# A change to a kernel

A Trainium2 kernel in raw Bass. Each change is traced through the code before it is run; then its result is given, and at the end why.

## The inputs

From the reference program:

~~~python
kernel_name = 'mk_decoder_postln_d1_seqx_r4_b80d73'
~~~

The reference program's inputs, by name, type and shape:

~~~text
x: float32 [2, 1024, 256]
ctx_1024: float32 [2, 64, 256]
mask_BxS2_ik0: int32 [2, 64]
L0_attn_qkv_w: float32 [768, 256]
L0_attn_qkv_b: float32 [768]
L0_attn_out_w: float32 [256, 256]
L0_attn_out_b: float32 [256]
L0_xattn_Wq: float32 [256, 256]
L0_xattn_Wk: float32 [256, 256]
L0_xattn_Wv: float32 [256, 256]
L0_xattn_Wo: float32 [256, 256]
L0_ffn_router_w: float32 [256, 16]
L0_ffn_router_b: float32 [16]
L0_ffn_w1: float32 [16, 256, 512]
L0_ffn_b1: float32 [16, 512]
L0_ffn_w2: float32 [16, 512, 256]
L0_ffn_b2: float32 [16, 256]
~~~

## The kernel

This version passes the check below. Parts that the changes do not touch are left out, as marked.

~~~python
from contextlib import ExitStack
import concourse.bass as bass
from concourse import mybir
from concourse.alu_op_type import AluOpType as ALU
F32 = mybir.dt.float32
F32R = mybir.dt.float32r
I32 = mybir.dt.int32
U32 = mybir.dt.uint32
ACT = mybir.ActivationFunctionType
AX = mybir.AxisListType
ds = bass.ds
P = 128
B, S, D = 2, 1024, 256
KD = D // P
NT = B * S // P
TPB = S // P
HEADS, DK, SK = 16, 16, 64
HPC = P // DK
PAIRS = HEADS // 2
VW = DK + 1
LG = PAIRS * 2 * VW
E, K, I = 16, 4, 512
KI = I // P
CAP = B * S
SLOT = 256
RW = D + 16
TOKENS = B * S
LEAST = (TOKENS * K) // SLOT
PAIRS_LEAST = LEAST // 2
PAIRS_MOST = (LEAST + E) // 2
NSTEP = 2 * PAIRS_MOST
SUM_BANKS = 5
EPS = 1e-5
NEG = -10000.0
HIDDEN = NEG * 4.0
POOL_SETUP = 23
TABLE_STEPS = 17
KEEP_OK, VO_OK, SETUP_DVE = 2, 13, 15
RAMP = 3
BIAS = 2
def done(t):
    return t + 1 + BIAS
def freed(t):
    return t + 1
def upto(t, ahead):
    return min(t + ahead, NT - 1) if isinstance(t, int) else t + ahead
def pipeline(eng, n, stages, ramp=None, ramp_steps=0):
    depth = max(skew for skew, _ in stages)
    first = depth + depth % 2 + 2
    pairs = (n - first) // 2
    def static(t):
        for skew, fn in ramp if t < ramp_steps else stages:
            if 0 <= t - skew < n:
                fn(t - skew, (t - skew) % 2, (t - skew) // 2)
    for t in range(first):
        static(t)
    if pairs > 0:
        with eng.Fori(first // 2, first // 2 + pairs) as i:
            for q in range(2):
                for skew, fn in stages:
                    par = (q - skew) % 2
                    half = (q - skew - par) // 2
                    fn(i * 2 + (q - skew), par, i + half)
    for t in range(first + 2 * max(pairs, 0), n + depth):
        static(t)
def pipeline_upto(eng, more, stages):
    depth = max(skew for skew, _ in stages)
    first = depth + depth % 2 + 2
    for t in range(first):
# ... lines 70 to 83 left out
def decoder_layer(nc, x, ctx, mask, qkv_w, qkv_b, out_w, out_b, wq, wk, wv, wo,
                  router_w, router_b, w1, b1, w2, b2, out):
    xg_dram = nc.dram_tensor("expert_rows", [E * CAP + SLOT, RW], F32, kind="Internal").ap()
    sum_dram = nc.dram_tensor("expert_sum", [TOKENS + SLOT, D], F32, kind="Internal").ap()
# ... lines 88 to 91 left out
    with ExitStack() as stack:
        names = []
        def sem(name):
            return stack.enter_context(nc.semaphore(name))
        def count(name):
            s = sem(name)
            names.append(s)
            return s
        def sb(name, shape, dt=F32, where=stack):
            return where.enter_context(nc.sbuf_tensor(name, shape, dt))
        ps = stack.enter_context(nc.psum_tensor("ps", [P, 8, 512], F32))
# ... lines 103 to 128 left out
        def sbe(name, shape, dt=F32):
            return sb(name, shape, dt, early)
        a_h, a_l = sbe("a_h", [P, KD, D], F32R), sbe("a_l", [P, KD, D], F32R)
        wvo_h, wvo_l = sbe("wvo_h", [P, KD, D], F32R), sbe("wvo_l", [P, KD, D], F32R)
# ... lines 133 to 158 left out
        sT_h, sT_l = sbe("sT_h", [P, 2, KD, 2, P], F32R), sbe("sT_l", [P, 2, KD, 2, P], F32R)
        q_h, q_l = sbe("q_h", [P, KD, 2, P], F32R), sbe("q_l", [P, KD, 2, P], F32R)
        prob = sbe("prob", [P, 2, S])
        pT_h, pT_l = sbe("pT_h", [P, TPB, P], F32R), sbe("pT_l", [P, TPB, P], F32R)
        cq = sbe("cq", [P, 2, KD, P])
        cpT = sbe("cpT", [P, PAIRS, P])
        nmax = sbe("nmax", [P, 2])
# ... lines 166 to 192 left out
        def sbs(name, shape, dt=F32):
            return sb(name, shape, dt, setup)
# ... lines 195 to 208 left out
        def sbl(name, shape, dt=F32):
            return sb(name, shape, dt, late)
# ... lines 211 to 251 left out
        vh = count("vh"); vl = count("vl"); xres = count("xres"); xTh = count("xTh"); xTl = count("xTl")
        q_ps = count("q_ps"); qh = count("qh"); ql = count("ql"); s_ps = count("s_ps")
        mx = count("mx"); mxs = count("mxs"); ex = count("ex"); tp = count("tp"); pth = count("pth"); ptl = count("ptl")
# ... lines 255 to 279 left out
        st_o = sem("st_o")
        def mm3(pe, o, ah, al, bh, bl, first, last):
            pe.matmul(o, ah, bh, start=first, stop=False)
            pe.matmul(o, ah, bl, start=False, stop=False)
            return pe.matmul(o, al, bh, start=False, stop=last)
# ... lines 285 to 287 left out
        def _(sp):
# ... lines 289 to 295 left out
            def load_x(t, p, k):
                sp.wait_ge(xT_ps, freed(t))
                sp.wait_ge(xres, freed(t))
                sp.dma_start(x_in[:, p], x_rows[ds(t * 2 * P, 2 * P), :].rearrange("(a p) d -> p a d", p=P)).then_inc(ld_x[p], 16)
            pipeline(sp, NT // 2, [(0, load_x)])
# ... lines 301 to 338 left out
        def _(pool):
# ... lines 340 to 378 left out
            def residual(t, p, k):
                if isinstance(t, int) and t == 0:
                    pool.wait_ge(c_dve, VO_OK)
                pool.wait_ge(ld_x[p], 16 * k + 16)
                pool.tensor_tensor(x_all[:, ds(t * 2, 2), :], x_in[:, p], vo[:].unsqueeze(1).broadcast_to([P, 2, D]), ALU.add).then_inc(xres, 1)
            pipeline(pool, NT // 2, [(0, residual)])
            pool.wait_ge(c_dve, SETUP_DVE)
            kv = 0
            def kv_step(ins, kv):
                ins.then_inc(kv_ok, 1)
                pool.wait_ge(kv_ok, kv + 1)
                return kv + 1
# ... lines 391 to 399 left out
            def root(t, p, k):
                pool.wait_ge(var, done(t))
                pool.tensor_tensor(rstd[:, p:p + 1], ve[:, p:p + 1], mhalf[:], ALU.pow).then_inc(rst, 1)
            def keep_x1(t, p, k):
                pool.wait_ge(x1, done(t))
                pool.tensor_copy(x_all[:, ds(t, 1), :], xs[:, ds(p, 1), :]).then_inc(x1k, 1)
            pipeline(pool, NT, [(0, root), (0, keep_x1)])
            def causal(t, p, k):
                if isinstance(t, int) and t < B:
                    pool.wait_ge(first_ok, t + 1)
                    pool.affine_select(prob[:, p].rearrange("p (h k) -> p h k", k=SK), prob[:, p].rearrange("p (h k) -> p h k", k=SK),
                                       [[0, HEADS], [-1, SK]], ALU.is_ge, HIDDEN, base=0, channel_multiplier=1).then_inc(causal_ok, 1)
            def root2(t, p, k):
                pool.wait_ge(cvar, done(t))
                pool.tensor_tensor(rstd[:, p:p + 1], ve[:, p:p + 1], mhalf[:], ALU.pow).then_inc(crst, 1)
            def dispatch(t, p, k):
                pool.wait_ge(lidx, done(t))
                pool.wait_ge(dest, done(t))
                pool.wait_ge(lw, done(t))
                pool.wait_ge(xdc, done(t))
                pool.sem_inc(passed, 1)
                for r in range(K):
                    pool.indirect_dma_start(
                        out=xg_dram, out_offset=bass.IndirectOffsetOnAxis(ap=idx[:, p, r:r + 1], axis=0),
                        in_=xd[:, p, r], in_offset=None).then_inc(sc_dma[p][r], 16)
            pool.wait_ge(ld_zero, 16 * (E * CAP // (4 * SLOT) + 2))
            pipeline(pool, NT, [(1, causal), (3, root2), (6, dispatch)])
            def split_w2(t, p, k):
                pool.wait_ge(w2h, done(t))
                pool.wait_ge(yps, freed(t))
                pool.tensor_tensor(w2_l[:, p], w2f[:, p], f(w2_h[:, p]), ALU.subtract).then_inc(w2l, 1)
            def results(t, p, k):
                pool.wait_ge(yok, done(t))
                pool.wait_ge(hmrow, done(t))
                if isinstance(t, int) and t == 0:
                    pool.wait_ge(ld_sum, 16 * (NT // 2))
                else:
                    for c in range(2):
                        pool.wait_ge(st_y[1 - p][c], 16 * k + 16 * p)
# ... lines 439 to 452 left out
        def _(pe):
            def turn(bank, w):
                for kc in range(KD):
                    for ko in range(KD):
                        mm = pe.transpose(ps[:, bank, kc * D + ko * P:kc * D + (ko + 1) * P],
                                          w[:, ko, kc * P:(kc + 1) * P], ident[:])
                mm.then_inc(c_pe, 1)
# ... lines 460 to 502 left out
            pe.wait_ge(c_pool, POOL_SETUP)
            def turn_x(t, p, k):
                pe.wait_ge(ld_x[p], 16 * k + 16)
                pe.wait_ge(sTl, freed(t))
                for kc in range(KD):
                    for a in range(2):
                        mm = pe.transpose(ps[:, p, (kc * 2 + a) * P:(kc * 2 + a + 1) * P], x_in[:, p, a, kc * P:(kc + 1) * P], ident[:])
                mm.then_inc(xT_ps, 1)
            def values(t, p, k):
                pe.wait_ge(sTl, done(t))
                pe.wait_ge(sTh, done(t))
                pe.wait_ge(vl, freed(t))
                for a in range(2):
                    for kc in range(KD):
                        mm = mm3(pe, ps[:, 2 + p, a * D:(a + 1) * D], sT_h[:, p, kc, a], sT_l[:, p, kc, a],
                                 wvo_h[:, kc], wvo_l[:, kc], kc == 0, kc == KD - 1)
                mm.then_inc(v_ps, 1)
            pipeline(pe, NT // 2, [(0, turn_x), (1, values)])
            pe.wait_ge(vl, done(NT // 2 - 1))
            pe.wait_ge(vh, done(NT // 2 - 1))
            pe.wait_ge(xTl, done(NT // 2 - 1))
            def query(t, p, k):
                if p:
                    return
                pe.wait_ge(ql, freed(k) + 1)
                for jc in range(KD):
                    for ic in range(KD):
                        mm = mm3(pe, ps[:, 6, jc * 2 * P:(jc + 1) * 2 * P],
                                 a_h[:, ic, jc * P:(jc + 1) * P], a_l[:, ic, jc * P:(jc + 1) * P],
                                 xT_h[:, ic, ds(t * P, 2 * P)], xT_l[:, ic, ds(t * P, 2 * P)], ic == 0, ic == KD - 1)
                mm.then_inc(q_ps, 1)
            def scores(t, p, k):
                pe.wait_ge(ql, done(k))
                pe.wait_ge(qh, done(k))
                pe.wait_ge(ex, freed(t))
                b = t // TPB
                for jc in range(KD):
                    for kh in range(2):
                        mm = mm3(pe, ps[:, 2 * p + kh, :], q_h[:, jc, p], q_l[:, jc, p],
                                 xT_h[:, jc, ds(b * S + kh * 512, 512)], xT_l[:, jc, ds(b * S + kh * 512, 512)],
                                 jc == 0, jc == KD - 1)
                mm.then_inc(s_ps, 1)
            def turn_p(t, p, k):
                pe.wait_ge(ex, done(t))
                pe.wait_ge(ptl, freed(t) + 1)
                for kt in range(TPB):
                    mm = pe.transpose(ps[:, 4 + kt // 4, (kt % 4) * P:(kt % 4 + 1) * P],
                                      prob[:, p, kt * P:(kt + 1) * P], ident[:])
                mm.then_inc(tp, 1)
            def attend(t, p, k):
                pe.wait_ge(ptl, done(t))
                pe.wait_ge(pth, done(t))
                pe.wait_ge(x1c, freed(t) + 1)
                b = t // TPB
                for kt in range(TPB):
                    mm = mm3(pe, ps[:, 7, 0:D], pT_h[:, kt], pT_l[:, kt],
                             v_h[:, ds(b * TPB + kt, 1), :].rearrange("p a d -> p (a d)"),
                             v_l[:, ds(b * TPB + kt, 1), :].rearrange("p a d -> p (a d)"), kt == 0, kt == TPB - 1)
                mm.then_inc(o_ps, 1)
            def turn_x1(t, p, k):
                pe.wait_ge(x1, done(t))
                for kc in range(KD):
                    mm = pe.transpose(ps[:, 7, D + kc * P:D + (kc + 1) * P], xs[:, p, kc * P:(kc + 1) * P], ident[:])
                mm.then_inc(t1, 1)
            def cquery(t, p, k):
                if not (isinstance(t, int) and t == 0):
                    cquery_of(t, p, k)
            def cquery_of(t, p, k):
                pe.wait_ge(cqc, freed(t) + 1)
                if not (isinstance(t, int) and t < 4):
                    pe.wait_ge(x2t, done(t - 4))
                for oc in range(KD):
                    for ic in range(KD):
                        mm = pe.matmul(ps[:, 4, oc * P:(oc + 1) * P], wqT[:, ic, oc * P:(oc + 1) * P],
                                       x1T[:, ic, ds(p * S + k * P, P)], start=ic == 0, stop=ic == KD - 1)
                mm.then_inc(cq_ps, 1)
            def cscores(t, p, k):
                if not (isinstance(t, int) and t == 0):
                    cscores_of(t, p, k)
            def cscores_of(t, p, k):
                pe.wait_ge(cqc, done(t))
                if isinstance(t, int) and 0 < t <= B:
                    pe.wait_ge(first_ok, t)
                else:
                    pe.wait_ge(csub, freed(t) + 1)
                for hc in range(KD):
                    pe.matmul(ps[:, hc], cq[:, p, hc], kb[:, p * KD + hc].rearrange("p h k -> p (h k)"), start=True, stop=False)
                    mm = pe.matmul(ps[:, hc], ones_r[0:1], hide_r[:, p].rearrange("p h k -> p (h k)"), start=False, stop=True)
                mm.then_inc(cs_ps, 1)
            def cturn_p(t, p, k):
                pe.wait_ge(cex, done(t))
                pe.wait_ge(cpc, freed(t) + 1)
                for g in range(PAIRS):
                    mm = pe.transpose(ps[:, 2 + g // 4, (g % 4) * P:(g % 4 + 1) * P],
                                      prob[:, p, g * P:(g + 1) * P], ident[:])
                mm.then_inc(ctp, 1)
            def cattend(t, p, k):
                pe.wait_ge(cpc, done(t))
                pe.wait_ge(co, freed(t) + 1)
                if not (isinstance(t, int) and t < 3):
                    pe.wait_ge(lgb, done(t - 3))
                for g in range(PAIRS):
                    mm = pe.matmul(ps[:, 5, g * 2 * VW:(g + 1) * 2 * VW], cpT[:, g], vb[:, p, g], start=True, stop=True)
                mm.then_inc(co_ps, 1)
            def turn_o(t, p, k):
                pe.wait_ge(co, done(t))
                pe.wait_ge(coc, freed(t) + 1)
                for kc in range(KD):
                    mm = pe.transpose(ps[:, 6, kc * P:(kc + 1) * P], octx[:, p, kc * P:(kc + 1) * P], ident[:])
                mm.then_inc(cot, 1)
            def project(t, p, k):
                pe.wait_ge(coc, done(t))
                pe.wait_ge(cres, freed(t) + 1)
                if not (isinstance(t, int) and t < 4):
                    pe.wait_ge(lcar, done(t - 4))
                for kc in range(KD):
                    mm = pe.matmul(ps[:, 7, 0:D], oT[:, kc], woT[:, kc], start=kc == 0, stop=kc == KD - 1)
                mm.then_inc(cy, 1)
            def turn_x2(t, p, k):
                pe.wait_ge(x2, done(t))
                pe.wait_ge(x2t, freed(t) + 1)
                pe.wait_ge(cqc, done(upto(t, 3)))
                for kc in range(KD):
                    mm = pe.transpose(ps[:, 4, D + kc * P:D + (kc + 1) * P], xs[:, p, kc * P:(kc + 1) * P], ident[:])
                mm.then_inc(t2, 1)
            def logits(t, p, k):
                pe.wait_ge(x2t, done(t))
                pe.wait_ge(lgb, freed(t) + 1)
                pe.wait_ge(co, done(upto(t, 1)))
                for kc in range(KD):
                    mm = pe.matmul(ps[:, 5, LG:LG + E], x2T[:, p, kc], rw[:, kc], start=kc == 0, stop=kc == KD - 1)
                mm.then_inc(lg_ps, 1)
            def positions(t, p, k):
                pe.wait_ge(lmk, done(t))
                pe.wait_ge(lcar, freed(t) + 1)
                pe.wait_ge(cres, done(upto(t, 2)))
                pe.matmul(ps[:, 7, D:D + E], tri_r[:], mk[:, p], start=True, stop=True)
                pe.matmul(ps[:, 7, D + E:D + 2 * E], ones_r[:], mk[:, p], start=True, stop=True).then_inc(pos_ps, 1)
            def last_turn_x1(t, p, k):
                if isinstance(t, int) and t == NT - 1:
                    pe.wait_ge(kv_ok, B * (KD + 4))
                    pe.wait_ge(mask_ok, 4 + B)
                    cquery_of(0, 0, 0)
                    cscores_of(0, 0, 0)
                turn_x1(t, p, k)
            pipeline(pe, NT, [(2, turn_p), (1, scores), (3, last_turn_x1), (0, query), (2, attend)])
            pe.wait_ge(x1c, done(NT - 1))
            pipeline(pe, NT, [(1, cscores), (3, turn_o), (4, turn_x2), (2, cturn_p), (6, positions), (3, project),
                              (0, cquery), (4, logits), (2, cattend)])
            pe.wait_ge(lcar, done(NT - 1))
            pe.wait_ge(csub, done(NT - 1))
            pe.wait_ge(cpc, done(NT - 1))
            pe.wait_ge(cqc, done(NT - 1))
            pe.wait_ge(lgb, done(NT - 1))
            pe.wait_ge(x2t, done(NT - 1))
            pe.wait_ge(ld_b2, 16)
            pe.wait_ge(lsh, done(NT - 1))
            for g in range(NT // 4):
                if g >= 2:
                    pe.wait_ge(sh_act, g - 1)
                for t in range(4 * g, 4 * g + 4):
# ... lines 664 to 677 left out
            def turn_g(t, p, k):
                pe.wait_ge(f_x[p], 16 * k + 16)
                pe.wait_ge(gtl, freed(t))
                for c in range(2):
                    for kc in range(KD):
                        mm = pe.transpose(ps[:, p, kc * SLOT + c * P:kc * SLOT + (c + 1) * P],
                                          xg[:, p, c, kc * P:(kc + 1) * P], ident[:])
                mm.then_inc(gt, 1)
            def up(t, p, k):
                pe.wait_ge(gtl, done(t))
                pe.wait_ge(gth, done(t))
                pe.wait_ge(w1l, done(t))
                pe.wait_ge(gel, freed(t))
                for j in range(KI):
                    for kc in range(KD):
                        mm = mm3(pe, ps[:, 2 + 2 * p + j // 2, (j % 2) * SLOT:(j % 2 + 1) * SLOT],
                                 w1_h[:, p, kc, j::KI], w1_l[:, p, kc, j::KI], gT_h[:, p, kc], gT_l[:, p, kc],
                                 kc == 0, kc == KD - 1)
                mm.then_inc(hps, 1)
            def down(t, p, k):
                pe.wait_ge(hl, done(t))
                pe.wait_ge(hh, done(t))
                pe.wait_ge(w2l, done(t))
                pe.wait_ge(yok, freed(t))
                for c in range(2):
                    for j in range(KI):
                        mm = mm3(pe, ps[:, 6 + p, c * D:(c + 1) * D], h_h[:, p, j, c * P:(c + 1) * P],
                                 h_l[:, p, j, c * P:(c + 1) * P], w2_h[:, p, j], w2_l[:, p, j], j == 0, j == KI - 1)
                mm.then_inc(yps, 1)
# ... lines 707 to 709 left out
        def _(act):
# ... lines 711 to 721 left out
            act.activation(a_h[:].rearrange("p k c -> p (k c)"), ps[:, 6], ACT.Copy).then_inc(c_act, 1)
            act.wait_ge(c_mm, 2)
            act.activation(wvo_h[:].rearrange("p k c -> p (k c)"), ps[:, 7], ACT.Copy).then_inc(c_act, 1)
            act.wait_ge(c_pe, 2)
            act.activation(wqT[:].rearrange("p k c -> p (k c)"), ps[:, 1], ACT.Copy).then_inc(c_act, 1)
            act.wait_ge(c_pe, 5)
            act.activation(woT[:].rearrange("p k c -> p (k c)"), ps[:, 4], ACT.Copy).then_inc(c_act, 1)
            def x_high(t, p, k):
                act.wait_ge(xT_ps, done(t))
                act.wait_ge(v_ps, freed(t))
                act.activation(sT_h[:, p].rearrange("p k a c -> p (k a c)"), ps[:, p], ACT.Copy).then_inc(sTh, 1)
                act.activation(xT_h[:, :, ds(t * 2 * P, 2 * P)], ps[:, p].rearrange("p (k c) -> p k c", k=KD), ACT.Copy).then_inc(xTh, 1)
            def v_high(t, p, k):
                act.wait_ge(v_ps, done(t))
                act.activation(v_h[:, ds(t * 2, 2), :].rearrange("p a d -> p (a d)"), ps[:, 2 + p], ACT.Copy).then_inc(vh, 1)
            pipeline(act, NT // 2, [(0, x_high), (1, v_high)])
            def q_high(t, p, k):
                if p:
                    return
                act.wait_ge(q_ps, done(k))
                act.wait_ge(s_ps, freed(t) + 1)
                for jc in range(KD):
                    ins = act.activation(q_h[:, jc].rearrange("p a c -> p (a c)"), ps[:, 6, jc * 2 * P:(jc + 1) * 2 * P], ACT.Identity,
                                         bias=u[:, jc:jc + 1])
                ins.then_inc(qh, 1)
            def p_high(t, p, k):
                act.wait_ge(tp, done(t))
                act.wait_ge(o_ps, freed(t) + 1)
                act.activation(pT_h[:].rearrange("p k c -> p (k c)"), ps[:, 4:6].rearrange("p b c -> p (b c)"),
                               ACT.Copy).then_inc(pth, 1)
            def exps(t, p, k):
                act.wait_ge(mxs, done(t))
                act.wait_ge(s_ps, done(t))
                act.wait_ge(tp, freed(t))
                act.wait_ge(ri, freed(t))
                act.activation(prob[:, p], ps[:, 2 * p:2 * p + 2].rearrange("p b c -> p (b c)"), ACT.Exp,
                               bias=nmaxs[:, p:p + 1], scale=1.0 / 16.0, accum_out=rsum[:, p:p + 1]).then_inc(ex, 1)
            def x1_turned(t, p, k):
                act.wait_ge(t1, done(t))
                act.activation(x1T[:, :, ds(t * P, P)], ps[:, 7, D:2 * D].rearrange("p (k c) -> p k c", c=P),
                               ACT.Copy).then_inc(x1c, 1)
            def q_out(t, p, k):
                if not (isinstance(t, int) and t == 0):
                    q_copy(t, p, k)
            def q_copy(t, p, k):
                act.wait_ge(cq_ps, done(t))
                act.wait_ge(cs_ps, freed(t))
                act.activation(cq[:, p].rearrange("p k c -> p (k c)"), ps[:, 4, 0:D], ACT.Copy).then_inc(cqc, 1)
            def last_x1_turned(t, p, k):
                if isinstance(t, int) and t == NT - 1:
                    q_copy(0, 0, 0)
                x1_turned(t, p, k)
            pipeline(act, NT, [(2, p_high), (3, last_x1_turned), (0, q_high), (1, exps)])
            def p_out(t, p, k):
                act.wait_ge(ctp, done(t))
                act.wait_ge(co_ps, freed(t) + 1)
                act.activation(cpT[:].rearrange("p k c -> p (k c)"), ps[:, 2:4].rearrange("p b c -> p (b c)"),
                               ACT.Copy).then_inc(cpc, 1)
            def o_out(t, p, k):
                act.wait_ge(cot, done(t))
                act.wait_ge(cy, freed(t) + 1)
                act.activation(oT[:].rearrange("p k c -> p (k c)"), ps[:, 6, 0:D], ACT.Copy).then_inc(coc, 1)
            def cexps(t, p, k):
                act.wait_ge(csub, done(t))
                act.activation(prob[:, p], prob[:, p], ACT.Exp, scale=0.25).then_inc(cex, 1)
            def x2_turned(t, p, k):
                act.wait_ge(t2, done(t))
                act.wait_ge(lg_ps, freed(t))
                act.activation(x2T[:, p].rearrange("p k c -> p (k c)"), ps[:, 4, D:2 * D], ACT.Copy).then_inc(x2t, 1)
            def keep_x2(t, p, k):
                act.wait_ge(x2, done(t))
                act.activation(x_all[:, ds(p * TPB + k, 1), :], xs[:, ds(p, 1), :], ACT.Copy).then_inc(x2k, 1)
            def pack(t, p, k):
                act.wait_ge(x2k, done(t))
                if not (isinstance(t, int) and t < 2):
                    for r in range(K):
                        act.wait_ge(sc_dma[p][r], 16 * k)
                act.sem_inc(passed, 1)
                act.activation(xd[:, p, :, 0:D], x_all[:, ds(p * TPB + k, 1), :].broadcast_to([P, K, D]), ACT.Copy).then_inc(xdc, 1)
            def rexps(t, p, k):
                act.wait_ge(lmx, done(t))
                act.activation(lexp[:, p], lg[:, p], ACT.Exp, bias=lmax[:, p:p + 1], accum_out=lsum[:, p:p + 1]).then_inc(lex, 1)
            pipeline(act, NT, [(3, o_out), (4, x2_turned), (2, p_out), (1, cexps), (0, q_out), (5, pack), (4, keep_x2), (4, rexps)],
                     ramp=[(3, o_out), (4, x2_turned), (2, p_out), (0, q_out), (1, cexps), (5, pack), (4, keep_x2), (4, rexps)], ramp_steps=RAMP)
            for g in range(NT // 4):
                act.wait_ge(sh_pe, g + 1)
# ... lines 808 to 811 left out
            def y_out(t, p, k):
                act.wait_ge(yps, done(t))
                act.wait_ge(hmon, done(t))
                if not (isinstance(t, int) and t < 2):
                    for c in range(2):
                        act.wait_ge(st_y[p][c], 16 * k)
                act.sem_inc(passed, 1)
                for c in range(2):
                    ins = act.activation(yb[:, p, c], ps[:, 6 + p, c * D:(c + 1) * D], ACT.Copy, scale=home_on[:, p, c, 1:2])
                ins.then_inc(yok, 1)
            def g_high(t, p, k):
                act.wait_ge(gt, done(t))
                act.wait_ge(hps, freed(t))
                act.activation(gT_h[:, p].rearrange("p k c -> p (k c)"), ps[:, p], ACT.Copy).then_inc(gth, 1)
            def gelus(t, p, k):
                act.wait_ge(hps, done(t))
                act.wait_ge(f_b1[p], 16 * k + 16)
                act.wait_ge(hl, freed(t))
                act.wait_ge(hh, freed(t))
                for j in range(KI):
                    ins = act.activation(hf[:, p, j], ps[:, 2 + 2 * p + j // 2, (j % 2) * SLOT:(j % 2 + 1) * SLOT],
                                         ACT.Gelu, bias=b1f[:, p, j:j + 1])
                ins.then_inc(gel, 1)
            def h_high(t, p, k):
                act.wait_ge(gel, done(t))
                act.wait_ge(yps, freed(t))
                act.activation(h_h[:, p], hf[:, p], ACT.Copy).then_inc(hh, 1)
# ... lines 839 to 847 left out
        def _(dve):
            n = [0]
            def step(ins):
                n[0] += 1
                ins.then_inc(c_dve, 1)
            def low(o, src, hi):
                step(dve.tensor_tensor(o, src, f(hi), ALU.subtract))
# ... lines 855 to 880 left out
            dve.wait_ge(c_mm, 5)
            step(dve.tensor_copy(v_sb[:].rearrange("p b d -> p (b d)"), ps[:, 2]))
            assert n[0] == SETUP_DVE, n[0]
            dve.wait_ge(c_pool, POOL_SETUP)
            def x_low(t, p, k):
                dve.wait_ge(xTh, done(t))
                dve.wait_ge(v_ps, freed(t))
                dve.tensor_tensor(sT_l[:, p].rearrange("p k a c -> p (k a c)"), ps[:, p], f(sT_h[:, p].rearrange("p k a c -> p (k a c)")),
                                  ALU.subtract).then_inc(sTl, 1)
                dve.wait_ge(sTl, done(t))
                dve.tensor_copy(xT_l[:, :, ds(t * 2 * P, 2 * P)], f(sT_l[:, p].rearrange("p k a c -> p k (a c)"))).then_inc(xTl, 1)
            def v_low(t, p, k):
                dve.wait_ge(vh, done(t))
                dve.tensor_tensor(v_l[:, ds(t * 2, 2), :].rearrange("p a d -> p (a d)"), ps[:, 2 + p],
                                  f(v_h[:, ds(t * 2, 2), :].rearrange("p a d -> p (a d)")), ALU.subtract).then_inc(vl, 1)
            pipeline(dve, NT // 2, [(0, x_low), (1, v_low)])
            def norm(t, p, src, dst, s_in, s_bn, s_ag, s_var, s_rst, s_out):
                dve.wait_ge(s_in, done(t))
                dve.bn_stats(bn[:, p], src).then_inc(s_bn, 1)
                dve.wait_ge(s_bn, done(t))
                dve.sem_inc(passed, 1)
                dve.bn_aggr(mv[:, p], bn[:, p]).then_inc(s_ag, 1)
                dve.wait_ge(s_ag, done(t))
                dve.tensor_scalar(ve[:, p:p + 1], mv[:, p, 1:2], EPS, None, ALU.add).then_inc(s_var, 1)
                dve.wait_ge(s_rst, done(t))
                dve.tensor_scalar(dst, src, mv[:, p, 0:1], rstd[:, p:p + 1], ALU.subtract, ALU.mult).then_inc(s_out, 1)
            dve.wait_ge(xres, done(NT // 2 - 1))
            def row_max(t, p, k):
                dve.wait_ge(s_ps, done(t))
                dve.wait_ge(ex, freed(t))
                dve.tensor_reduce(nmax[:, p:p + 1], ps[:, 2 * p:2 * p + 2].rearrange("p b c -> p (b c)"), AX.X, ALU.max).then_inc(mx, 1)
                dve.wait_ge(mx, done(t))
                dve.tensor_scalar(nmaxs[:, p:p + 1], nmax[:, p:p + 1], -1.0 / 16.0, None, ALU.mult).then_inc(mxs, 1)
            def q_low(t, p, k):
                if p:
                    return
                dve.wait_ge(qh, done(k))
                dve.wait_ge(s_ps, freed(t) + 1)
                for jc in range(KD):
                    ins = dve.scalar_tensor_tensor(q_l[:, jc].rearrange("p a c -> p (a c)"), ps[:, 6, jc * 2 * P:(jc + 1) * 2 * P], u[:, jc:jc + 1],
                                                   f(q_h[:, jc].rearrange("p a c -> p (a c)")), ALU.add, ALU.subtract)
                ins.then_inc(ql, 1)
            def p_low(t, p, k):
                dve.wait_ge(pth, done(t))
                dve.wait_ge(o_ps, freed(t) + 1)
                dve.tensor_tensor(pT_l[:].rearrange(flat), ps[:, 4:6].rearrange("p b c -> p (b c)"), f(pT_h[:].rearrange(flat)),
                                  ALU.subtract).then_inc(ptl, 1)
            def finish(t, p, k):
                dve.wait_ge(ex, done(t))
                dve.reciprocal(rinv[:, p:p + 1], rsum[:, p:p + 1]).then_inc(ri, 1)
                dve.wait_ge(ri, done(t))
                dve.wait_ge(o_ps, done(t))
                dve.scalar_tensor_tensor(yres[:, p], ps[:, 7, 0:D], rinv[:, p:p + 1],
                                         x_all[:, ds(t, 1), :].rearrange("p a d -> p (a d)"), ALU.mult, ALU.add).then_inc(res, 1)
                dve.wait_ge(t1, freed(t))
                dve.wait_ge(x1k, freed(t))
                norm(t, p, yres[:, p], xs[:, p], res, bns, bna, var, rst, x1)
            pipeline(dve, NT, [(3, finish), (2, p_low), (1, row_max), (0, q_low)])
            heads = "p (h k) -> p h k"
            def scored(t, p):
                if isinstance(t, int) and t < B:
                    return prob[:, p].rearrange(heads, k=SK)
                return ps[:, 0:2].rearrange("p b (h k) -> p (b h) k", k=SK)
            def head_max(t, p, k):
                dve.wait_ge(cs_ps, done(t))
                if isinstance(t, int) and t < B:
                    dve.tensor_copy(prob[:, p], ps[:, 0:2].rearrange("p b c -> p (b c)")).then_inc(first_ok, 1)
                    dve.wait_ge(causal_ok, t + 1)
                dve.tensor_reduce(hmax[:, p], scored(t, p), AX.X, ALU.max).then_inc(cmx, 1)
            def sub_max(t, p, k):
                dve.wait_ge(cmx, done(t))
                dve.wait_ge(ctp, freed(t))
                dve.tensor_tensor(prob[:, p].rearrange(heads, k=SK), scored(t, p),
                                  hmax[:, p].unsqueeze(2).broadcast_to([P, HEADS, SK]), ALU.subtract).then_inc(csub, 1)
            pv = ps[:, 5, 0:PAIRS * 2 * VW].rearrange("p (h c) -> p h c", c=VW)
            def head_inv(t, p, k):
                dve.wait_ge(co_ps, done(t))
                dve.reciprocal(hinv[:, p].unsqueeze(2), pv[:, :, DK:VW]).then_inc(cinv, 1)
            def head_norm(t, p, k):
                dve.wait_ge(cinv, done(t))
                dve.wait_ge(cot, freed(t))
                dve.tensor_tensor(octx[:, p].rearrange("p (h d) -> p h d", d=DK), pv[:, :, 0:DK],
                                  hinv[:, p].unsqueeze(2).broadcast_to([P, HEADS, DK]), ALU.mult).then_inc(co, 1)
            def residual2(t, p, k):
                dve.wait_ge(cy, done(t))
                dve.tensor_tensor(yres[:, p], ps[:, 7, 0:D],
                                  x_all[:, ds(p * TPB + k, 1), :].rearrange("p a d -> p (a d)"), ALU.add).then_inc(cres, 1)
            def stats2(t, p, k):
                dve.wait_ge(cres, done(t))
                dve.bn_stats(bn[:, p], yres[:, p]).then_inc(cbns, 1)
            def aggr2(t, p, k):
                dve.wait_ge(cbns, done(t))
                dve.sem_inc(passed, 1)
                dve.bn_aggr(mv[:, p], bn[:, p]).then_inc(cbna, 1)
            def var2(t, p, k):
                dve.wait_ge(cbna, done(t))
                dve.tensor_scalar(ve[:, p:p + 1], mv[:, p, 1:2], EPS, None, ALU.add).then_inc(cvar, 1)
            def norm2(t, p, k):
                dve.wait_ge(crst, done(t))
                dve.wait_ge(t2, freed(t))
                dve.wait_ge(x2k, freed(t))
                dve.tensor_scalar(xs[:, p], yres[:, p], mv[:, p, 0:1], rstd[:, p:p + 1], ALU.subtract, ALU.mult).then_inc(x2, 1)
            def logits_out(t, p, k):
                dve.wait_ge(lg_ps, done(t))
                dve.wait_ge(co_ps, done(upto(t, 2)))
                dve.tensor_tensor(lg[:, p], ps[:, 5, LG:LG + E], rb[:], ALU.add).then_inc(lgb, 1)
            def logits_max(t, p, k):
                dve.wait_ge(lgb, done(t))
                dve.tensor_reduce(lmax[:, p:p + 1], lg[:, p], AX.X, ALU.max, negate=True).then_inc(lmx, 1)
            def router_inv(t, p, k):
                dve.wait_ge(lex, done(t))
                dve.reciprocal(linv[:, p:p + 1], lsum[:, p:p + 1]).then_inc(lin, 1)
            def router_probs(t, p, k):
                dve.wait_ge(lin, done(t))
                dve.tensor_scalar(rp[:, p], lexp[:, p], linv[:, p:p + 1], None, ALU.mult).then_inc(lpr, 1)
            def largest(t, p, k):
                dve.wait_ge(lpr, done(t))
                dve.sem_inc(passed, 1)
                dve.max(mx8[:, p], rp[:, p]).then_inc(l8, 1)
            def chosen(t, p, k):
                dve.wait_ge(l8, done(t))
                dve.sem_inc(passed, 1)
                dve.max_index(ix8[:, p], mx8[:, p], rp[:, p]).then_inc(li8, 1)
                dve.tensor_reduce(wsum[:, p:p + 1], mx8[:, p, 0:K], AX.X, ALU.add).then_inc(lws, 1)
            def chosen_float(t, p, k):
                dve.wait_ge(li8, done(t))
                dve.tensor_copy(ixf[:, p], ix8[:, p, 0:K]).then_inc(lif, 1)
                dve.wait_ge(lws, done(t))
                dve.reciprocal(winv[:, p:p + 1], wsum[:, p:p + 1]).then_inc(lwi, 1)
            def one_hot(t, p, k):
                dve.wait_ge(lif, done(t))
                dve.tensor_tensor(oh[:, p], iota16[:].unsqueeze(1).broadcast_to([P, K, E]),
                                  ixf[:, p].unsqueeze(2).broadcast_to([P, K, E]), ALU.is_equal).then_inc(loh, 1)
            def chosen_mask(t, p, k):
                dve.wait_ge(loh, done(t))
                dve.wait_ge(pos_ps, freed(t))
                with nc.allow_low_precision(reason="a sum of zeros and at most a one is exact"):
                    dve.tensor_reduce(mk[:, p], oh[:, p].rearrange("p r e -> p e r"), AX.X, ALU.add).then_inc(lmk, 1)
            def all_shares(t, p, k):
                dve.wait_ge(lmk, done(t))
                dve.scalar_tensor_tensor(shares[:, ds(p * TPB + k, 1), :].rearrange("p a e -> p (a e)"), rp[:, p], winv[:, p:p + 1],
                                         f(mk[:, p]), ALU.mult, ALU.mult).then_inc(lsh, 1)
            def rows_of(t, p, k):
                dve.wait_ge(pos_ps, done(t))
                dve.wait_ge(cy, done(upto(t, 3)))
                dve.wait_ge(lcar, freed(t) + 1)
                dve.tensor_tensor(pos[:, p], ps[:, 7, D:D + E], carry[:], ALU.add).then_inc(lpos, 1)
            def next_rows(t, p, k):
                dve.wait_ge(pos_ps, done(t))
                dve.tensor_tensor(carry[:], ps[:, 7, D + E:D + 2 * E], carry[:], ALU.add).then_inc(lcar, 1)
            def pick_rows(t, p, k):
                dve.wait_ge(lpos, done(t))
                dve.tensor_tensor(ohp[:, p], oh[:, p], pos[:, p].unsqueeze(1).broadcast_to([P, K, E]), ALU.mult).then_inc(lohp, 1)
            def slots(t, p, k):
                dve.wait_ge(lohp, done(t))
                dve.tensor_reduce(slotf[:, p], ohp[:, p], AX.X, ALU.add).then_inc(lsl, 1)
            def indices(t, p, k):
                dve.wait_ge(lsl, done(t))
                for r in range(K):
                    if not (isinstance(t, int) and t < 2):
                        dve.wait_ge(sc_dma[p][r], 16 * k)
                dve.tensor_copy(idx[:, p], slotf[:, p]).then_inc(lidx, 1)
                dve.tensor_scalar(xd[:, p, :, D], xd[:, p, :, D], float(P), None, ALU.add).then_inc(dest, 1)
                dve.wait_ge(lwi, done(t))
                dve.tensor_scalar(xd[:, p, :, D + 1], mx8[:, p, 0:K], winv[:, p:p + 1], None, ALU.mult).then_inc(lw, 1)
# ... lines 1046 to 1050 left out
            def tstep(ins):
                m[0] += 1
                ins.then_inc(tb_dve, 1)
                dve.wait_ge(tb_dve, m[0])
            NB = CAP // SLOT
# ... lines 1056 to 1083 left out
            def split_w1(t, p, k):
                dve.wait_ge(f_w1[p], 16 * k + 16)
                dve.wait_ge(hps, freed(t))
                dve.tensor_copy(w1_h[:, p], w1f[:, p]).then_inc(w1h, 1)
                dve.wait_ge(w1h, done(t))
                dve.tensor_tensor(w1_l[:, p], w1f[:, p], f(w1_h[:, p]), ALU.subtract).then_inc(w1l, 1)
            def w2_high(t, p, k):
                dve.wait_ge(f_w2[p], 16 * k + 16)
                dve.wait_ge(yps, freed(t))
                dve.tensor_copy(w2_h[:, p], w2f[:, p]).then_inc(w2h, 1)
            def home_in(t, p, k):
                dve.wait_ge(f_x[p], 16 * k + 16)
                dve.wait_ge(hmon, freed(t))
                dve.tensor_copy(home[:, p], xg[:, p, :, D:D + 2]).then_inc(hm, 1)
            def home_further(t, p, k):
                dve.wait_ge(hm, done(t))
                dve.wait_ge(hmrow, freed(t))
                dve.wait_ge(yok, freed(t))
                dve.tensor_copy(home_on[:, p], home[:, p]).then_inc(hmon, 1)
            def g_low(t, p, k):
                dve.wait_ge(gth, done(t))
                dve.wait_ge(hps, freed(t))
                dve.tensor_tensor(gT_l[:, p].rearrange(flat), ps[:, p], f(gT_h[:, p].rearrange(flat)), ALU.subtract).then_inc(gtl, 1)
            def h_low(t, p, k):
                dve.wait_ge(hh, done(t))
                dve.wait_ge(yps, freed(t))
                dve.tensor_tensor(h_l[:, p], hf[:, p], f(h_h[:, p]), ALU.subtract).then_inc(hl, 1)
            def home_rows(t, p, k):
                dve.wait_ge(hmon, done(t))
                if not (isinstance(t, int) and t < 2):
                    for c in range(2):
                        dve.wait_ge(st_y[p][c], 16 * k)
                dve.tensor_copy(home_row[:, p], home_on[:, p, :, 0]).then_inc(hmrow, 1)
# ... lines 1117 to 1119 left out
            def shifts(m):
                dve.wait_ge(erst, m + 1)
                if m >= 2:
                    dve.wait_ge(eo, 2 * m - 2)
                dve.scalar_tensor_tensor(shift[:, m % 2], tmv[:, m % 2, :, 0], -1.0, trstd[:, m % 2], ALU.mult, ALU.mult).then_inc(shift_ok, 1)
# ... lines 1125 to 1140 left out
_INS = ['x', 'ctx_1024', 'mask_BxS2_ik0', 'L0_attn_qkv_w', 'L0_attn_qkv_b', 'L0_attn_out_w', 'L0_attn_out_b',
        'L0_xattn_Wq', 'L0_xattn_Wk', 'L0_xattn_Wv', 'L0_xattn_Wo', 'L0_ffn_router_w', 'L0_ffn_router_b',
        'L0_ffn_w1', 'L0_ffn_b1', 'L0_ffn_w2', 'L0_ffn_b2']
def kernel(**inputs):
# ... lines 1145 to 1149 left out
    for name in _INS:
        a = np.ascontiguousarray(inputs[name])
        arrays[f"in_{name}"] = a
        args.append(nc.dram_tensor(f"in_{name}", a.shape, mybir.dt.from_np(a.dtype), kind="ExternalInput").ap())
    args.append(nc.dram_tensor("out", (B, S, D), F32, kind="ExternalOutput").ap())
# ... lines 1155 to 1158 left out
~~~

## The check

Each version is built for the chip and then run in the instruction-level simulator with its race detector on. The run must end, and the outputs must be finite and agree with the reference within bounds. A version can fail by a data race, a semaphore race, a deadlock, NaN or inf, wrong values, a read of memory that it has not written, or a refusal by the build. The simulator fills memory that was never written with NaN and refuses most reads of bytes that still belong to an earlier tile.

## Change 1, to the kernel above

~~~diff
--- before.py
+++ after.py
@@ -44,6 +44,8 @@
     return t + 1
 def upto(t, ahead):
     return min(t + ahead, NT - 1) if isinstance(t, int) else t + ahead
+def score_bank(t, p):
+    return 4 if isinstance(t, int) and t == 0 else 2 * p
 def pipeline(eng, n, stages, ramp=None, ramp_steps=0):
     depth = max(skew for skew, _ in stages)
     first = depth + depth % 2 + 2
@@ -517,13 +519,10 @@
                         mm = mm3(pe, ps[:, 2 + p, a * D:(a + 1) * D], sT_h[:, p, kc, a], sT_l[:, p, kc, a],
                                  wvo_h[:, kc], wvo_l[:, kc], kc == 0, kc == KD - 1)
                 mm.then_inc(v_ps, 1)
-            pipeline(pe, NT // 2, [(0, turn_x), (1, values)])
-            pe.wait_ge(vl, done(NT // 2 - 1))
-            pe.wait_ge(vh, done(NT // 2 - 1))
-            pe.wait_ge(xTl, done(NT // 2 - 1))
             def query(t, p, k):
-                if p:
-                    return
+                if not p and not (isinstance(t, int) and t == 0):
+                    query_of(t, p, k)
+            def query_of(t, p, k):
                 pe.wait_ge(ql, freed(k) + 1)
                 for jc in range(KD):
                     for ic in range(KD):
@@ -532,16 +531,32 @@
                                  xT_h[:, ic, ds(t * P, 2 * P)], xT_l[:, ic, ds(t * P, 2 * P)], ic == 0, ic == KD - 1)
                 mm.then_inc(q_ps, 1)
             def scores(t, p, k):
+                if not (isinstance(t, int) and t == 0):
+                    scores_of(t, p, k)
+            def scores_of(t, p, k):
                 pe.wait_ge(ql, done(k))
                 pe.wait_ge(qh, done(k))
                 pe.wait_ge(ex, freed(t))
                 b = t // TPB
                 for jc in range(KD):
                     for kh in range(2):
-                        mm = mm3(pe, ps[:, 2 * p + kh, :], q_h[:, jc, p], q_l[:, jc, p],
+                        mm = mm3(pe, ps[:, score_bank(t, p) + kh, :], q_h[:, jc, p], q_l[:, jc, p],
                                  xT_h[:, jc, ds(b * S + kh * 512, 512)], xT_l[:, jc, ds(b * S + kh * 512, 512)],
                                  jc == 0, jc == KD - 1)
                 mm.then_inc(s_ps, 1)
+            def values_and_first(t, p, k):
+                last = isinstance(t, int) and t == NT // 2 - 1
+                if last:
+                    pe.wait_ge(xTh, done(TPB // 2 - 1))
+                    pe.wait_ge(xTl, done(TPB // 2 - 1))
+                    query_of(0, 0, 0)
+                values(t, p, k)
+                if last:
+                    scores_of(0, 0, 0)
+            pipeline(pe, NT // 2, [(0, turn_x), (1, values_and_first)])
+            pe.wait_ge(vl, done(NT // 2 - 1))
+            pe.wait_ge(vh, done(NT // 2 - 1))
+            pe.wait_ge(xTl, done(NT // 2 - 1))
             def turn_p(t, p, k):
                 pe.wait_ge(ex, done(t))
                 pe.wait_ge(ptl, freed(t) + 1)
@@ -645,7 +660,8 @@
                     cquery_of(0, 0, 0)
                     cscores_of(0, 0, 0)
                 turn_x1(t, p, k)
-            pipeline(pe, NT, [(2, turn_p), (1, scores), (3, last_turn_x1), (0, query), (2, attend)])
+            pipeline(pe, NT, [(2, turn_p), (1, scores), (3, last_turn_x1), (0, query), (2, attend)],
+                     ramp=[(1, scores), (2, turn_p), (3, last_turn_x1), (0, query), (2, attend)], ramp_steps=3)
             pe.wait_ge(x1c, done(NT - 1))
             pipeline(pe, NT, [(1, cscores), (3, turn_o), (4, turn_x2), (2, cturn_p), (6, positions), (3, project),
                               (0, cquery), (4, logits), (2, cattend)])
@@ -734,16 +750,21 @@
             def v_high(t, p, k):
                 act.wait_ge(v_ps, done(t))
                 act.activation(v_h[:, ds(t * 2, 2), :].rearrange("p a d -> p (a d)"), ps[:, 2 + p], ACT.Copy).then_inc(vh, 1)
-            pipeline(act, NT // 2, [(0, x_high), (1, v_high)])
             def q_high(t, p, k):
-                if p:
-                    return
+                if not p and not (isinstance(t, int) and t == 0):
+                    q_high_of(t, p, k)
+            def q_high_of(t, p, k):
                 act.wait_ge(q_ps, done(k))
                 act.wait_ge(s_ps, freed(t) + 1)
                 for jc in range(KD):
                     ins = act.activation(q_h[:, jc].rearrange("p a c -> p (a c)"), ps[:, 6, jc * 2 * P:(jc + 1) * 2 * P], ACT.Identity,
                                          bias=u[:, jc:jc + 1])
                 ins.then_inc(qh, 1)
+            def v_high_and_first(t, p, k):
+                if isinstance(t, int) and t == NT // 2 - 1:
+                    q_high_of(0, 0, 0)
+                v_high(t, p, k)
+            pipeline(act, NT // 2, [(0, x_high), (1, v_high_and_first)])
             def p_high(t, p, k):
                 act.wait_ge(tp, done(t))
                 act.wait_ge(o_ps, freed(t) + 1)
@@ -754,7 +775,7 @@
                 act.wait_ge(s_ps, done(t))
                 act.wait_ge(tp, freed(t))
                 act.wait_ge(ri, freed(t))
-                act.activation(prob[:, p], ps[:, 2 * p:2 * p + 2].rearrange("p b c -> p (b c)"), ACT.Exp,
+                act.activation(prob[:, p], ps[:, score_bank(t, p):score_bank(t, p) + 2].rearrange("p b c -> p (b c)"), ACT.Exp,
                                bias=nmaxs[:, p:p + 1], scale=1.0 / 16.0, accum_out=rsum[:, p:p + 1]).then_inc(ex, 1)
             def x1_turned(t, p, k):
                 act.wait_ge(t1, done(t))
@@ -893,7 +914,6 @@
                 dve.wait_ge(vh, done(t))
                 dve.tensor_tensor(v_l[:, ds(t * 2, 2), :].rearrange("p a d -> p (a d)"), ps[:, 2 + p],
                                   f(v_h[:, ds(t * 2, 2), :].rearrange("p a d -> p (a d)")), ALU.subtract).then_inc(vl, 1)
-            pipeline(dve, NT // 2, [(0, x_low), (1, v_low)])
             def norm(t, p, src, dst, s_in, s_bn, s_ag, s_var, s_rst, s_out):
                 dve.wait_ge(s_in, done(t))
                 dve.bn_stats(bn[:, p], src).then_inc(s_bn, 1)
@@ -904,22 +924,34 @@
                 dve.tensor_scalar(ve[:, p:p + 1], mv[:, p, 1:2], EPS, None, ALU.add).then_inc(s_var, 1)
                 dve.wait_ge(s_rst, done(t))
                 dve.tensor_scalar(dst, src, mv[:, p, 0:1], rstd[:, p:p + 1], ALU.subtract, ALU.mult).then_inc(s_out, 1)
-            dve.wait_ge(xres, done(NT // 2 - 1))
             def row_max(t, p, k):
+                if not (isinstance(t, int) and t == 0):
+                    row_max_of(t, p, k)
+            def row_max_of(t, p, k):
                 dve.wait_ge(s_ps, done(t))
                 dve.wait_ge(ex, freed(t))
-                dve.tensor_reduce(nmax[:, p:p + 1], ps[:, 2 * p:2 * p + 2].rearrange("p b c -> p (b c)"), AX.X, ALU.max).then_inc(mx, 1)
+                dve.tensor_reduce(nmax[:, p:p + 1], ps[:, score_bank(t, p):score_bank(t, p) + 2].rearrange("p b c -> p (b c)"), AX.X, ALU.max).then_inc(mx, 1)
                 dve.wait_ge(mx, done(t))
                 dve.tensor_scalar(nmaxs[:, p:p + 1], nmax[:, p:p + 1], -1.0 / 16.0, None, ALU.mult).then_inc(mxs, 1)
             def q_low(t, p, k):
-                if p:
-                    return
+                if not p and not (isinstance(t, int) and t == 0):
+                    q_low_of(t, p, k)
+            def q_low_of(t, p, k):
                 dve.wait_ge(qh, done(k))
                 dve.wait_ge(s_ps, freed(t) + 1)
                 for jc in range(KD):
                     ins = dve.scalar_tensor_tensor(q_l[:, jc].rearrange("p a c -> p (a c)"), ps[:, 6, jc * 2 * P:(jc + 1) * 2 * P], u[:, jc:jc + 1],
                                                    f(q_h[:, jc].rearrange("p a c -> p (a c)")), ALU.add, ALU.subtract)
                 ins.then_inc(ql, 1)
+            def v_low_and_first(t, p, k):
+                last = isinstance(t, int) and t == NT // 2 - 1
+                if last:
+                    q_low_of(0, 0, 0)
+                v_low(t, p, k)
+                if last:
+                    row_max_of(0, 0, 0)
+            pipeline(dve, NT // 2, [(0, x_low), (1, v_low_and_first)])
+            dve.wait_ge(xres, done(NT // 2 - 1))
             def p_low(t, p, k):
                 dve.wait_ge(pth, done(t))
                 dve.wait_ge(o_ps, freed(t) + 1)
~~~

### Trace

**1. The hunks in order.**
- `score_bank(t, p)`: 4 when `t` is the Python int 0, otherwise `2 * p`.
- PE: `query`/`scores` skip int 0, and `query_of`/`scores_of` do the work. `values_and_first` runs them for t=0 around `values(7)`, using banks 6, 3, 4 and 5 and new waits on `xTh`, `xTl`. The closing waits on `vl`, `vh`, `xTl` move below it.
- PE attention pipeline: gains a ramp of 3 steps with `scores` ahead of `turn_p`.
- ACT: `q_high_of(0)` moves ahead of `v_high(7)`; `exps` reads `score_bank`.
- DVE: `q_low_of(0)` goes before `v_low(7)` and `row_max_of(0)` after it; `row_max` reads `score_bank`; the `xres` wait moves below.

**2. Does the t=7 branch run, exactly once?** For n = NT//2 = 8 the depth is 1, so `first` = 4 and `pairs` = 2. Static steps are 0..3, the loop covers 4..7, and the tail is `range(8, 9)`. At step 8 the skew-1 stage gets int t=7, p=1, k=3, so `t == NT // 2 - 1` holds there. Inside the loop `t` is an expression and the test is false. All three engines use skew 1, so each inserts its part once.
The NT pipeline has depth 3 and `first` = 6, so t=0 reaches `query`, `scores`, `q_high`, `exps`, `row_max` and `q_low` as an int. The skips take effect once each. `exps` has no skip, and `exps(0)` still runs at step 1.

**3. Is there a cycle at the seam?** With BIAS 2, `done(t)` = t+3 and `freed(t)` = t+1.
- PE: `xTh`, `xTl` ≥ done(3) = 6; `ql` ≥ 2 (met by the bias); query into bank 6; `values(7)` needs `sTl`, `sTh` ≥ 10 and `vl` ≥ 8, i.e. `v_low(5)`; then `scores_of(0)` needs `ql`, `qh` ≥ 3.
- ACT: `x_high(7)` and `v_high(6)` are already issued; `q_high_of(0)` needs `q_ps` ≥ 3 and `s_ps` ≥ 2; then `v_high(7)`.
- DVE: `x_low(7)`, `v_low(6)`; `q_low_of(0)` needs `qh` ≥ 3; `v_low(7)` needs `vh` ≥ 10; `row_max_of(0)` needs `s_ps` ≥ 3.

The chain is query, q_high, q_low, while `values(7)` depends only on `x_high(7)`, `x_low(7)` and `v_low(5)`. `vh` depends on `values(7)`, which precedes `scores_of(0)`. `scores_of(0)` depends on `q_low_of(0)`, which precedes `row_max_of(0)`. Every edge points backward; no cycle.

**4. Are the operands of the early query and scores written?** `query_of(0,0,0)` reads `xT_h[:, ic, 0:256]`, and `scores_of(0)` reads columns 0..1023, since b = 0. Each x trip writes 256 columns, so trips 0..3 fill 1024. `pe.wait_ge(xTh, done(TPB // 2 - 1))` and its `xTl` twin ask for exactly trip 3. Later x trips write columns from 1024 up, disjoint from these reads.
`a_h` is written by ACT before its x pipeline, and `values(6)` on PE already waited for `sTh`, a later ACT instruction. The PSUM page of the Trainium skill calls the ScalarE and VectorE queues strict FIFO. The writer of `a_l` and that of `u` are in left-out lines; setup work on DVE precedes `sTl`, which PE saw in `values(6)` and passes on to ACT through `q_ps`. Pool setup is likewise behind `c_pool`, awaited by PE and DVE. No earlier read than the set-up order allows is visible.

**5. Do banks 4, 5 and 6 clash with setup readers?** Printed readers are `a_h` from bank 6 and `woT` from bank 4, both ACT, before `x_high(0)`; readers in left-out lines, if any, on ACT or DVE before the x pipeline, are covered by `sTh`/`sTl` too. The x phase itself uses only 0, 1 (`turn_x`) and 2, 3 (`values`).
The skill's PSUM page makes two engines on one bank and quadrant a collision even for reads, so the overlap at the seam matters. PE `values(7)` writes bank 3 while ACT and DVE take turns on bank 6, DVE after `qh`. PE `scores_of(0)` writes 4 and 5 while `v_high(7)` or `v_low(7)` reads 3. These banks are disjoint.

**6. Who still holds 4 and 5 when `turn_p(0)` writes them?** Step 2 of the ramp runs `scores(1)` and then `turn_p(0)`, which has `pe.wait_ge(ex, done(t))`, 3. `exps(0)` raises `ex` after reading `ps[:, 4:6]`, and it waited on `mxs`, which follows `row_max_of(0)` through `mx`. Both readers are finished. All three users of t=0 compute bank 4: PE, ACT and DVE each pass int 0.

**7. `scores(1)` goes into banks 2 and 3 earlier than `turn_p(0)`.** Those banks last held values 6 and 7. The waits on `vl` and `vh` ≥ 10 stand after the x pipeline and before this one, so `v_high(7)` and `v_low(7)` have read them. While ACT reads 4, 5 for `exps(0)`, PE writes 2, 3. `scores(2)` at step 3 writes 0, 1; `xTl` ≥ 10 implies `x_low(7)` and, through `xTh`, `x_high(7)`.

**8. Does the reordered ramp hang?** At step 2, `scores(1)` wants `ql`, `qh` ≥ 3 and `ex` ≥ 2, all met. `turn_p(0)` wants `ex` ≥ 3, from ACT step 1, which needs only `mxs` and `s_ps` of trip 0. `query(2)` wants `ql` ≥ 3. ACT step 2: `p_high(0)` after `tp`, `q_high(2)` after `q_ps` ≥ 4 and `s_ps` ≥ 4, `exps(1)` after `mxs` ≥ 4. DVE: `p_low(0)`, `row_max(1)`, `q_low(2)`. `attend(0)` gets `ptl` ≥ 3. At step 3 `turn_p(1)` gets `ex` ≥ 4, and `scores(2)` gets `ql` ≥ 4. Progress continues. A middle trip such as t=8 uses the old order and banks `2 * p`; the last, t=15, likewise.

**9. Buffer reuse and counters.** `q_high(2)` overwrites `q_h` only at `s_ps` ≥ 4, after scores 0 and 1; `q_low(2)` has the same wait for `q_l`. `query(2)` overwrites bank 6 after `ql` ≥ 3. Apart from the bias, each counter keeps one incrementing engine and its trip order: t=0, then 1, then 2. `nmax` column 0 is rewritten at t=2 after its trip-0 reader. The `xres` wait still precedes `finish`, the first DVE reader of `x_all`. `q_h`, `q_l` and `nmax` are separate `sbe` tensors beside `sT_h`; no new allocation appears.

**10. Legality.** Slice bounds from `score_bank` are Python ints; a two-bank read on ACT and DVE is the same shape as before. Each matmul stays in one 512-column bank. The helper names are defined before the pipeline calls them.

**11. Forecast.** No fault was found. The riskiest access is the t=0 scores in banks 4 and 5, shared with `turn_p(0)`; `pe.wait_ge(ex, done(t))` closes it, and the `vl`/`vh` waits close banks 2 and 3. A small doubt remains for unseen setup lines. The version is expected to pass.

Verdict before the run: it passes the check (chance of passing: 92 in 100).

### Result

The version passed the check.

## Why change 1 passed

A near version deadlocked:

~~~text
DeadlockException: Deadlock detected!
simulate(): machine quiescent with 9 timeline(s) still parked — deadlock:
  Core 0: DVE waits for PE, PE waits for DVE.
  The program has branches, so an instruction said to be still to come may never run.
  Core 0: DVE is stuck at I-3995 (EventSemaphore, just before kernel.py:934): s_ps (Sem131) is 2 and must be >= 3. PE I-1271 (Matmult, kernel.py:286) would add 1, but comes 14 instructions after I-1257, where PE is stuck; 6 more instructions would add to it.
[cut]
~~~

From that version to this one:

~~~diff
--- before.py
+++ after.py
@@ -546,13 +546,12 @@
                 mm.then_inc(s_ps, 1)
             def values_and_first(t, p, k):
-                if isinstance(t, int) and t == NT // 2 - 3:
-                    pe.wait_ge(xTh, done(0))
-                    pe.wait_ge(xTl, done(0))
-                    query_of(0, 0, 0)
-                if isinstance(t, int) and t == NT // 2 - 2:
+                last = isinstance(t, int) and t == NT // 2 - 1
+                if last:
                     pe.wait_ge(xTh, done(TPB // 2 - 1))
                     pe.wait_ge(xTl, done(TPB // 2 - 1))
+                    query_of(0, 0, 0)
+                values(t, p, k)
+                if last:
                     scores_of(0, 0, 0)
-                values(t, p, k)
             pipeline(pe, NT // 2, [(0, turn_x), (1, values_and_first)])
             pe.wait_ge(vl, done(NT // 2 - 1))
@@ -763,5 +762,5 @@
                 ins.then_inc(qh, 1)
             def v_high_and_first(t, p, k):
-                if isinstance(t, int) and t == NT // 2 - 3:
+                if isinstance(t, int) and t == NT // 2 - 1:
                     q_high_of(0, 0, 0)
                 v_high(t, p, k)
@@ -946,9 +945,10 @@
                 ins.then_inc(ql, 1)
             def v_low_and_first(t, p, k):
-                if isinstance(t, int) and t == NT // 2 - 3:
+                last = isinstance(t, int) and t == NT // 2 - 1
+                if last:
                     q_low_of(0, 0, 0)
-                if isinstance(t, int) and t == NT // 2 - 1:
+                v_low(t, p, k)
+                if last:
                     row_max_of(0, 0, 0)
-                v_low(t, p, k)
             pipeline(dve, NT // 2, [(0, x_low), (1, v_low_and_first)])
             dve.wait_ge(xres, done(NT // 2 - 1))
~~~

The early trip 0 could most easily break in which trips receive a Python int. With n = 8 and skew 1, `pipeline` has `first` = 4 and `pairs` = 2. The second stage therefore gets int 0 to 2, loop expressions for 3 to 6, and int 7 in the tail. Only the test `isinstance(t, int) and t == NT // 2 - 1` matches an int, once on each engine. The order around it also holds: `v_low(7)` precedes `row_max_of(0)`, so PE gets `vl` before DVE waits for scores.

The near version tested `NT // 2 - 3` and `NT // 2 - 2`, which are 5 and 6. Those tests never hold, so `query_of`, `scores_of`, `q_high_of` and `q_low_of` vanished. Only `row_max_of(0)`, at 7, was emitted. The message fits: DVE needs `s_ps` at 3 = `done(0)`, and it is 2, the starting bias. `v_low(7)` stood behind that wait, so PE most likely hung on `pe.wait_ge(vl, done(NT // 2 - 1))`; the message does not name PE's wait. Moving `v_low` first alone would not have helped, since nothing raises `ql` to 3 for `scores(1)` (not run). The rule comes from the code's `pipeline`; the message agrees.

On a chip. No chip run of this version is shown, and a pass in the simulator leaves that open.

The trace in hindsight. The forecast was right. Step 2 decided it: it found int t=7 in the tail at step 8 and a false test inside the loop, exactly what the near version got wrong. Step 3 added the acyclic order, with `v_low(7)` ahead of `row_max_of(0)`. Recounted, `done(7)` = 10, `done(3)` = 6, `vl` ≥ 8 means `v_low(5)`, and the ramp waits of step 8 agree with the code. Steps 4 and 5 partly rested on left-out setup lines, namely the writers of `a_l` and `u` and any unseen readers of banks 4 to 6. The pass settles that doubt for the simulator only.

To carry over. When work is hoisted into one trip of a partly looped software pipeline under an `isinstance(t, int)` test, compute which trips of that stage are static, and check that every engine's half fires there. Then check that no engine waits for the hoisted result ahead of work that its producer still needs.
